# A change to a kernel

A Trainium2 kernel in raw Bass. Each change is traced through the code before it is run; then its result is given, and at the end why.

## The inputs

From the reference program:

~~~python
kernel_name = 'mk_dlrm_tower_d1_rec_r8_64daf3'
~~~

The reference program's inputs, by name, type and shape:

~~~text
r_dense_output: float32 [2048, 128]
ids: int32 [2048, 26]
tbl_0: float32 [12500, 128]
tbl_1: float32 [1250, 128]
tbl_2: float32 [125000, 128]
tbl_3: float32 [1000, 128]
tbl_4: float32 [12500, 128]
tbl_5: float32 [1000, 128]
tbl_6: float32 [1000, 128]
tbl_7: float32 [1000, 128]
tbl_8: float32 [1000, 128]
tbl_9: float32 [1250, 128]
tbl_10: float32 [1250, 128]
tbl_11: float32 [1000, 128]
tbl_12: float32 [12500, 128]
tbl_13: float32 [12500, 128]
tbl_14: float32 [1250, 128]
tbl_15: float32 [1000, 128]
tbl_16: float32 [12500, 128]
tbl_17: float32 [12500, 128]
tbl_18: float32 [1000, 128]
tbl_19: float32 [1250, 128]
tbl_20: float32 [1000, 128]
tbl_21: float32 [12500, 128]
tbl_22: float32 [1250, 128]
tbl_23: float32 [12500, 128]
tbl_24: float32 [1250, 128]
tbl_25: float32 [1250, 128]
W_top1: float32 [607, 512]
b_top1: float32 [512]
W_top2: float32 [512, 256]
b_top2: float32 [256]
W_top3: float32 [256, 1]
~~~

## The kernel

This version passes the check below.

~~~python
from contextlib import ExitStack
import concourse.bass as bass
import numpy as np
from concourse import mybir
P = 128
B, D = 2048, 128
TABLES = 26
SLOTS = TABLES + 1
TILES = B // P
BLOCK_TILES = 4
BLOCKS = TILES // BLOCK_TILES
BLOCK = BLOCK_TILES * P
PAIR = 2 * P
ONEHOT_TABLES = [3, 5, 6, 7, 8, 11, 15]
GATHERED = [t for t in range(TABLES) if t not in ONEHOT_TABLES]
ONE, GATH = len(ONEHOT_TABLES), len(GATHERED)
SLOT_TABLES = GATHERED + ONEHOT_TABLES
VOCAB = 1000
CHUNKS = 8
CHUNK_ROWS = VOCAB // CHUNKS
HALF = CHUNKS // 2
HALVES = 2
ONEHOT_BUFFERS = 3
UNITS_OH = 2 * ONE
FILLS = UNITS_OH // 2
START_FILLS = (ONE + 1) // 2 + 1
HALF_BUFFER = [n % ONEHOT_BUFFERS for n in range(HALVES * UNITS_OH - 1)] + [1]
assert ONE == 7 and ONEHOT_BUFFERS == 3, "the order of the steps below counts on it"
def half_buffer(n):
    return HALF_BUFFER[n % len(HALF_BUFFER)]
def since_reuse(n):
    return next(d for d in range(1, len(HALF_BUFFER)) if half_buffer(n - d) == half_buffer(n))
TR_SLOTS = 1 + GATH
TR_GROUPS = [range(s, min(s + 4, TR_SLOTS)) for s in range(0, TR_SLOTS, 4)]
SHARE = 4
SIDE = SLOTS - 1
ROWS = SLOTS * SHARE - 1
COPIES = [(j, SLOTS * j // 64 * 64, SLOTS * j + SIDE) for j in reversed(range(SHARE))]
QUADS = P // SHARE
GRAM_UNIT = 8
UNITS = QUADS // GRAM_UNIT
COPY_WAITS = (SHARE - 1) * UNITS * BLOCK_TILES
PAIRS = SLOTS * (SLOTS - 1) // 2
COLUMNS = -(-(PAIRS + 1) // 3) * 3
KP = COLUMNS // 3
H1, H2 = 512, 256
N1 = H1 // P
PARTS = {False: {1: (0, BLOCK_TILES)}, True: {1: (0, BLOCK_TILES)}}
PAIR_UNITS = 4
SPLIT_PRODUCTS = [(0, 0), (1, 0), (0, 1)]
BANKS = 3
def turns(last):
    single, double = [], []
    for h in range(2):
        v = h * ONE
        gathers = not (last and h == 1)
        single += [("slots", 2 * h, g) for g in range(len(TR_GROUPS))]
        single += [("onehot", v + x) for x in range(3) if gathers]
        single += [("slots", 2 * h + 1, g) for g in range(len(TR_GROUPS))]
        top = h in PARTS[last]
        single += [("onehot", v + x) for x in range(3, ONE - 1 if top else ONE) if gathers]
        double += [("gram", t, u) for t in (2 * h, 2 * h + 1) for u in range(UNITS)]
        if top:
            first, tiles = PARTS[last][h]
            single += [("pairsT", first, k) for k in range(3)]
            single += [("onehot", v + ONE - 1)] if gathers else []
            single += [("h2", first, m) for m in range(tiles // 2)]
            double += [("pairs", first, n) for n in range(PAIR_UNITS)] + [("h1", first, n) for n in range(2)]
    mailboxes = {f"bank{k}": single[k::BANKS] for k in range(BANKS)}
    return mailboxes | {f"banks{k}": double[k::2] for k in range(2)}
USES = {last: turns(last) for last in (False, True)}
MAILBOXES = list(USES[False])
MAILBOX_OF = {last: {use: m for m in MAILBOXES for use in USES[last][m]} for last in (False, True)}
START_USES = {m: len(range(int(m[-1]), ONE, BANKS)) if m.startswith("bank") and m[:5] != "banks" else 0
              for m in MAILBOXES}
def pair_base(g):
    return g * (g - 1) // 2
def unit_slots(n):
    slots = list(range(8 * n + 1, min(8 * n + 9, SLOTS)))
    half = len(slots) // 2
    return [(g, k if k < half else 4 + k - half) for k, g in enumerate(slots)]
def build(nc, dense, ids, ids_t, tables, w1, w2, b2, w3, y):
    f32, f32r, f16, i32 = mybir.dt.float32, mybir.dt.float32r, mybir.dt.float16, mybir.dt.int32
    ALU = mybir.AluOpType
    ACT = mybir.ActivationFunctionType
    dense_v = dense.rearrange("(p t) d -> p t d", t=TILES)
    ids_v = ids.rearrange("(p t) f -> p t f", t=TILES)
    ctx = ExitStack()
    with ctx:
        def sb(name, shape, dt=f32):
            return ctx.enter_context(nc.sbuf_tensor(name, shape, dt))
        def sem(name):
            return ctx.enter_context(nc.semaphore(name))
        emb = sb("emb", [P, BLOCK_TILES, TR_SLOTS, D])
        emb_t = sb("emb_t", [P, 2, P, SLOTS])
        staged = sb("staged", [P, 2, P, ONE])
        ids_sb = sb("ids_sb", [P, BLOCK_TILES, TABLES], i32)
        hi = sb("hi", [CHUNK_ROWS, ONE, CHUNKS, D], f32r)
        lo = sb("lo", [CHUNK_ROWS, ONE, CHUNKS, D], f32r)
        onehot = sb("onehot", [CHUNK_ROWS, ONEHOT_BUFFERS, HALF, PAIR], f32r)
        ids_f = sb("ids_f", [ONE, B], f16)
        pick = sb("pick", [ONE, ONE], f16)
        row_i = sb("row_i", [P, CHUNKS], i32)
        row_f = sb("row_f", [P, CHUNKS])
        ident = sb("ident", [P, P])
        gram = sb("gram", [P, BLOCK_TILES, QUADS, SIDE])
        pairs = sb("pairs", [P, SHARE, COLUMNS])
        top_in = sb("top_in", [P, 4, 2, BLOCK], f32r)
        w1_sb = [sb(f"w1_{part}", [P, 4, H1], f32r) for part in ("hi", "lo")]
        w2_sb = [sb(f"w2_{part}", [P, N1, H2], f32r) for part in ("hi", "lo")]
        w3_sb = sb("w3_sb", [P, H2])
        b2_sb = sb("b2_sb", [P, H2])
        y_block = sb("y_block", [P, BLOCK_TILES])
        y_sb = sb("y_sb", [P, TILES])
        dense_in = [top_in[:, 0, a, :] for a in range(2)]
        pairs_in = [top_in[0:KP, 1:4, a, :] for a in range(2)]
        h1_in = [[top_in[:, k, a, :] for k in (1, 2, 0, 3)] for a in range(2)]
        h2 = pairs[:, 0:BLOCK_TILES, 0:H2]
        emb_t_row = emb_t[:, :, :, :].rearrange("p a b c -> p (a b c)")
        in_emb_t = BLOCK_TILES // 2 * P * SLOTS // (CHUNKS * D)
        raw_rows = [emb_t_row[:, k * CHUNKS * D:(k + 1) * CHUNKS * D] for k in range(in_emb_t)]
        raw_rows.append(pairs[:, :, :].rearrange("p j n -> p (j n)")[:, 0:CHUNKS * D])
        raw = [rows[0:CHUNK_ROWS, :].rearrange("p (c d) -> p c d", c=CHUNKS) for rows in raw_rows]
        ids_raw = gram[0:ONE, :, :, :].bitcast(i32).rearrange("p t q g -> p (t q g)")[:, 0:B]
        w2_raw = gram[:, :, :, :].rearrange("p t q g -> p (t q g)")[:, B:B + N1 * H2].rearrange("p (k n) -> p k n", k=N1)
        w1_raw = emb[:, 3, :, :].rearrange("p s d -> p (s d)")[:, 0:5 * H1].rearrange("p (k n) -> p k n", k=5)
        bank_ps = [ctx.enter_context(nc.psum_tensor(f"bank_ps{k}", [P, 4, P], f32)) for k in range(BANKS)]
        ids_ps = ctx.enter_context(nc.psum_tensor("ids_ps", [P, 2, PAIR], f32))
        gram_ps = [ctx.enter_context(nc.psum_tensor(f"gram_ps{k}", [P, GRAM_UNIT, P], f32)) for k in range(2)]
        ids_ready = [sem(f"ids_ready{i}") for i in range(BLOCK_TILES)]
        dense_ready = [sem(f"dense_ready{i}") for i in range(BLOCK_TILES)]
        gathered = [sem(f"gathered{i}") for i in range(BLOCK_TILES)]
        raw_ready = [sem(f"raw_ready{k}") for k in range(ONE)]
        ids_t_ready = sem("ids_t_ready")
        w1_ready = sem("w1_ready")
        w2_ready = sem("w2_ready")
        vectors_ready = sem("vectors_ready")
        hi_made = sem("hi_made")
        lo_made = sem("lo_made")
        ids_f_made = sem("ids_f_made")
        zeroed = sem("zeroed")
        consts_made = sem("consts_made")
        rows_made = sem("rows_made")
        columns_made = sem("columns_made")
        w1_summed = sem("w1_summed")
        act_copied = sem("act_copied")
        dve_copied = sem("dve_copied")
        w_hi_made = sem("w_hi_made")
        w_lo_made = sem("w_lo_made")
        dense_hi_made = sem("dense_hi_made")
        dense_lo_made = sem("dense_lo_made")
        pairs_hi_made = sem("pairs_hi_made")
        h1_hi_made = sem("h1_hi_made")
        ids_spread = sem("ids_spread")
        onehot_ready = sem("onehot_ready")
        onehot_used = sem("onehot_used")
        moved = sem("moved")
        h2_biased = sem("h2_biased")
        h2_folded = sem("h2_folded")
        y_ready = sem("y_ready")
        y_stored = sem("y_stored")
        gather_begun, spread_begun = sem("gather_begun"), sem("spread_begun")
        full = {m: sem(f"{m}_full") for m in MAILBOXES}
        taken = {m: sem(f"{m}_taken") for m in MAILBOXES}
        takers = {m: 2 if m.startswith("banks") else 1 for m in MAILBOXES}
        def wait_full(eng, at, use):
            b, last = at
            m = MAILBOX_OF[last][use]
            filled = [[x for x in USES[z][m] if x[0] != "onehot"] for z in (False, last)]
            eng.wait_ge(full[m], b * len(filled[0]) + (filled[1].index(use) + 1))
        def takes(at, use, more):
            b, last = at
            m = MAILBOX_OF[last][use]
            return b * (takers[m] * len(USES[False][m])) \
                + takers[m] * (START_USES[m] + USES[last][m].index(use) + more)
        def wait_empty(eng, at, use):
            eng.wait_ge(taken[MAILBOX_OF[at[1]][use]], takes(at, use, 1))
        def wait_taken(eng, at, use):
            eng.wait_ge(taken[MAILBOX_OF[at[1]][use]], takes(at, use, 2))
        def halves(at, v):
            return at[0] * (HALVES * UNITS_OH) + HALVES * (ONE + v)
        def bank(at, use):
            m = MAILBOX_OF[at[1]][use]
            return bank_ps[int(m[-1])], full[m], taken[m]
        def banks(at, use):
            m = MAILBOX_OF[at[1]][use]
            return gram_ps[int(m[-1])], full[m], taken[m]
        def row(ps):
            return ps.rearrange("n g c -> n (g c)")
        block = ctx.enter_context(nc.Block())
        def load_raw(eng, k):
            table = tables[ONEHOT_TABLES[k]].rearrange("(p c) d -> p c d", c=CHUNKS)
            for rows in (slice(0, 112), slice(112, CHUNK_ROWS)):
                eng.dma_start(raw[k][rows, :, :], table[rows, :, :]).then_inc(raw_ready[k], 16)
        @block.sync
        def _(sp):
            def load_tile(t, i):
                sp.dma_start(ids_sb[:, i:i + 1, :], ids_v[:, bass.ds(t, 1), :]).then_inc(ids_ready[i], 16)
                sp.dma_start(emb[:, i, 0:1, :], dense_v[:, bass.ds(t, 1), :]).then_inc(dense_ready[i], 16)
            load_tile(0, 0)
            for k in range(1, ONE):
                load_raw(sp, k)
            load_tile(1, 1)
            sp.dma_start(w2_raw, w2.rearrange("(k p) n -> p k n", p=P)).then_inc(w2_ready, 16)
            sp.dma_start(b2_sb[:, :], b2.rearrange("(a n) -> a n", a=1).to_broadcast([P, H2])).then_inc(vectors_ready, 16)
            sp.dma_start(w3_sb[:, :], w3.rearrange("(a n) o -> a (n o)", a=1).to_broadcast([P, H2]))\
              .then_inc(vectors_ready, 16)
            sp.dma_start(w1_raw[:, 3, :], w1[0:D, :]).then_inc(w1_ready, 16)
            sp.dma_start(w1_raw[:, 4, :], w1[D + COLUMNS:D + COLUMNS + D, :]).then_inc(w1_ready, 16)
            sp.dma_start(w1_raw[0:KP, 0:3, :], w1[D:D + COLUMNS, :].rearrange("(k p) n -> p k n", p=KP))\
              .then_inc(w1_ready, 16)
            load_tile(2, 2)
            sp.wait_ge(w_hi_made, 3)
            sp.wait_ge(w_lo_made, 3)
            load_tile(3, 3)
            with sp.Fori(1, BLOCKS) as b:
                for i in range(BLOCK_TILES):
                    wait_taken(sp, (b - 1, False), ("slots", i, len(TR_GROUPS) - 1))
                    load_tile(b * BLOCK_TILES + i, i)
            sp.wait_ge(y_ready, BLOCKS - 1 + len(PARTS[True]))
            sp.dma_start(y.rearrange("(p t) o -> p (t o)", t=TILES), y_sb[:, :]).then_inc(y_stored, 16)
            sp.wait_ge(y_stored, 16)
        @block.gpsimd
        def _(pool):
            pool.memset(ident[:, :], 0.0).then_inc(zeroed, 1)
            pool.memset(pick[:, :], 0.0).then_inc(zeroed, 1)
            pool.iota(row_i[:, :], pattern=[[1, CHUNKS]], base=0, channel_multiplier=CHUNKS).then_inc(consts_made, 1)
            pool.wait_ge(zeroed, 2)
            pool.affine_select(out=ident[:, :], in_=ident[:, :], compare_op=ALU.not_equal, fill=1.0, base=0,
                               pattern=[[-1, P]], channel_multiplier=1).then_inc(consts_made, 1)
            pool.affine_select(out=pick[:, :], in_=pick[:, :], compare_op=ALU.not_equal, fill=1.0, base=0,
                               pattern=[[-1, ONE]], channel_multiplier=1).then_inc(consts_made, 1)
            with pool.Fori(0, BLOCKS) as b:
                for i in range(BLOCK_TILES):
                    pool.wait_ge(ids_ready[i], b * 16 + 16)
                    pool.sem_inc(gather_begun, 1)
                    for s, t in enumerate(GATHERED):
                        pool.indirect_dma_start(
                            emb[:, i, 1 + s, :], None, tables[t],
                            bass.IndirectOffsetOnAxis(ap=ids_sb[:, i, t:t + 1], axis=0),
                        ).then_inc(gathered[i], 16)
        @block.scalar
        def _(act):
            act.dma_start(ids_raw, ids_t).then_inc(ids_t_ready, 16)
            load_raw(act, 0)
            for k in range(ONE):
                act.wait_ge(raw_ready[k], 32)
                act.activation(hi[:, k, :, :], raw[k], ACT.Copy).then_inc(hi_made, 1)
            def stage(ps, u, free):
                act.activation(staged[:, :, :, u], ps[:, 0:2, :], ACT.Copy).then_inc(free, 1)
            for u in range(ONE):
                act.wait_ge(onehot_used, HALVES * (u + 1))
                stage(bank_ps[u % BANKS], u, taken[f"bank{u % BANKS}"])
                if u == 3:
                    act.wait_ge(w2_ready, 16)
                    act.activation(w2_sb[0][:, :, :], w2_raw, ACT.Copy).then_inc(w_hi_made, 1)
                if u == 4:
                    act.wait_ge(w1_ready, 3 * 16)
                    act.activation(w1_sb[0][0:KP, 0:3, :], w1_raw[0:KP, 0:3, :], ACT.Copy).then_inc(w_hi_made, 1)
                if u == 5:
                    act.wait_ge(w1_summed, 1)
                    act.activation(w1_sb[0][:, 3, :], w1_raw[:, 3, :], ACT.Copy).then_inc(w_hi_made, 1)
            act.wait_ge(taken[f"bank{(ONE - 1) % BANKS}"], 1 + ONE // BANKS)
            act.wait_ge(columns_made, 1)
            def run_block(at):
                def take_onehot(v):
                    ps, _, free = bank(at, ("onehot", v))
                    act.wait_ge(onehot_used, halves(at, v + 1))
                    stage(ps, v % ONE, free)
                def move_staged(i):
                    act.activation(emb_t[:, i % 2, :, TR_SLOTS:SLOTS], staged[:, i % 2, :, :], ACT.Copy)\
                       .then_inc(moved, 1)
                def take_slots(i):
                    for g, slots in enumerate(TR_GROUPS):
                        use = ("slots", i, g)
                        ps, _, free = bank(at, use)
                        wait_full(act, at, use)
                        n = len(slots)
                        act.activation(emb_t[:, i % 2, :, slots[0]:slots[0] + n],
                                       ps[:, 0:n, :].rearrange("d f p -> d p f"), ACT.Copy).then_inc(free, 1)
                def take_gram(i, u):
                    use = ("gram", i, u)
                    ps, _, free = banks(at, use)
                    wait_full(act, at, use)
                    for n, (j, start, end) in enumerate(COPIES):
                        if n:
                            last.then_inc(act_copied, 1)
                            act.wait_ge(act_copied, at[0] * COPY_WAITS + ((i * UNITS + u) * (SHARE - 1) + n))
                        last = act.activation(gram[start:end, i, u * GRAM_UNIT:u * GRAM_UNIT + GRAM_UNIT // 2, :],
                                              ps[start:end, 0:GRAM_UNIT // 2, j * SIDE:(j + 1) * SIDE], ACT.Copy)
                    last.then_inc(free, 1)
                def take_pairs(first, tiles):
                    lanes = tiles * QUADS
                    for n in range(PAIR_UNITS):
                        use = ("pairs", first, n)
                        ps, _, free = banks(at, use)
                        wait_full(act, at, use)
                        for g, place in (x for x in unit_slots(n) if x[1] < 4):
                            last = act.activation(
                                pairs[0:lanes, :, pair_base(g):pair_base(g + 1)],
                                ps[0:lanes, place, 0:SHARE * SLOTS].rearrange("q (j f) -> q j f", j=SHARE)[:, :, 0:g], ACT.Copy)
                        last.then_inc(free, 1)
                def split_first_in(first, tiles):
                    lanes = tiles * QUADS
                    for k in range(3):
                        use = ("pairsT", first, k)
                        ps, _, _ = bank(at, use)
                        wait_full(act, at, use)
                        act.activation(pairs_in[0][:, k, 0:tiles * P].rearrange("k (q j) -> k q j", j=SHARE),
                                       ps[0:KP, :, 0:lanes].rearrange("k j q -> k q j"), ACT.Copy)\
                           .then_inc(pairs_hi_made, 1)
                def first_relu(first, tiles):
                    for n in range(2):
                        use = ("h1", first, n)
                        ps, _, _ = banks(at, use)
                        wait_full(act, at, use)
                        for k in range(2):
                            act.activation(h1_in[0][2 * n + k][:, 0:tiles * P],
                                           row(ps[:, 4 * k:4 * k + 4, :])[:, 0:tiles * P], ACT.Relu)\
                               .then_inc(h1_hi_made, 1)
                for h in range(2):
                    i, v = 2 * h, h * ONE
                    more = not (at[1] and h == 1)
                    top = h in PARTS[at[1]]
                    def gather(*units):
                        for x in units:
                            if more:
                                take_onehot(v + x)
                    def staged_all(u):
                        if u >= 0:
                            wait_taken(act, at, ("onehot", u))
                        else:
                            m = MAILBOX_OF[False]["onehot", UNITS_OH - 1]
                            uses = USES[False][m]
                            act.wait_ge(taken[m], at[0] * len(uses)
                                        + (START_USES[m] + uses.index(("onehot", UNITS_OH - 1)) + 2 - len(uses)))
                    if h == 0:
                        staged_all(-1)
                        move_staged(i)
                        move_staged(i + 1)
                    take_slots(i)
                    if h == 1:
                        move_staged(i + 1)
                    if more:
                        act.wait_ge(moved, at[0] * BLOCK_TILES + (i + 2))
                    gather(0)
                    take_gram(i, 0)
                    take_gram(i, 1)
                    if not more:
                        take_slots(i + 1)
                    gather(1)
                    take_gram(i, 2)
                    take_gram(i, 3)
                    gather(2)
                    if more:
                        take_slots(i + 1)
                    gather(3)
                    take_gram(i + 1, 0)
                    take_gram(i + 1, 1)
                    if not top:
                        gather(4)
                        take_gram(i + 1, 2)
                        gather(5, 6)
                        staged_all(v + 6)
                        move_staged(i + 2)
                        take_gram(i + 1, 3)
                    else:
                        part = PARTS[at[1]][h]
                        take_gram(i + 1, 2)
                        take_gram(i + 1, 3)
                        gather(4)
                        take_pairs(*part)
                        gather(5)
                        split_first_in(*part)
                        first_relu(*part)
                        gather(6)
            with act.Fori(0, BLOCKS - 1) as b:
                run_block((b, False))
            run_block((BLOCKS - 1, True))
        @block.vector
        def _(dve):
            dve.wait_ge(ids_t_ready, 16)
            dve.tensor_copy(ids_f[:, :], ids_raw).then_inc(ids_f_made, 1)
            dve.wait_ge(ids_f_made, 1)
            dve.wait_ge(consts_made, 3)
            dve.tensor_copy(row_f[:, :], row_i[:, :]).then_inc(rows_made, 1)
            dve.wait_ge(rows_made, 1)
            def make_onehot(k, s, n):
                dve.tensor_tensor(
                    onehot[:, half_buffer(n), :, :],
                    ids_ps[0:CHUNK_ROWS, k, :].unsqueeze(1).to_broadcast([CHUNK_ROWS, HALF, PAIR]),
                    row_f[0:CHUNK_ROWS, s * HALF:(s + 1) * HALF].unsqueeze(2)
                    .to_broadcast([CHUNK_ROWS, HALF, PAIR]),
                    ALU.is_equal).then_inc(onehot_ready, 1)
            for u in range(ONE):
                dve.wait_ge(hi_made, u + 1)
                dve.tensor_tensor(lo[:, u, :, :], raw[u], hi[:, u, :, :].bitcast(f32), ALU.subtract)\
                   .then_inc(lo_made, 1)
                dve.wait_ge(ids_spread, u // 2 + 1)
                for s in range(HALVES):
                    n = HALVES * u + s
                    place = HALVES * (UNITS_OH - ONE) + n
                    if n >= since_reuse(place):
                        dve.wait_ge(onehot_used, n + 1 - since_reuse(place))
                    make_onehot(u % 2, s, place)
                if u == 4:
                    dve.wait_ge(w1_ready, 3 * 16)
                    dve.tensor_tensor(w1_raw[:, 3, :], w1_raw[:, 3, :], w1_raw[:, 4, :], ALU.add).then_inc(w1_summed, 1)
            dve.wait_ge(lo_made, ONE)
            dve.memset(pairs[:, :, PAIRS:PAIRS + 1], 1.0)
            dve.memset(pairs[:, :, PAIRS + 1:COLUMNS], 0.0).then_inc(columns_made, 1)
            def next_onehot(at, v, s):
                if v >= (ONE if at[1] else UNITS_OH + 2):
                    return
                if v % 2 == 0 and s == 0:
                    dve.wait_ge(ids_spread, at[0] * FILLS + (START_FILLS + v // 2))
                dve.wait_ge(onehot_used, halves(at, v) + (s + 1 - since_reuse(HALVES * v + s)))
                make_onehot(v % 2, s, HALVES * v + s)
            next_onehot((0, False), 0, 0)
            next_onehot((0, False), 0, 1)
            dve.wait_ge(w_hi_made, 1)
            dve.tensor_tensor(w2_sb[1][:, :, :], w2_raw, w2_sb[0][:, :, :].bitcast(f32), ALU.subtract)\
               .then_inc(w_lo_made, 1)
            next_onehot((0, False), 1, 0)
            dve.wait_ge(w_hi_made, 2)
            dve.tensor_tensor(w1_sb[1][0:KP, 0:3, :], w1_raw[0:KP, 0:3, :], w1_sb[0][0:KP, 0:3, :].bitcast(f32),
                              ALU.subtract).then_inc(w_lo_made, 1)
            dve.wait_ge(w_hi_made, 3)
            dve.wait_ge(w1_summed, 1)
            dve.tensor_tensor(w1_sb[1][:, 3, :], w1_raw[:, 3, :], w1_sb[0][:, 3, :].bitcast(f32), ALU.subtract)\
               .then_inc(w_lo_made, 1)
            dve.wait_ge(vectors_ready, 2 * 16)
            def run_block(at):
                def take_gram(i, u):
                    use = ("gram", i, u)
                    ps, _, free = banks(at, use)
                    wait_full(dve, at, use)
                    for n, (j, start, end) in enumerate(COPIES):
                        if n:
                            last.then_inc(dve_copied, 1)
                            dve.wait_ge(dve_copied, at[0] * COPY_WAITS + ((i * UNITS + u) * (SHARE - 1) + n))
                        last = dve.tensor_copy(gram[start:end, i, u * GRAM_UNIT + GRAM_UNIT // 2:(u + 1) * GRAM_UNIT, :],
                                               ps[start:end, GRAM_UNIT // 2:GRAM_UNIT, j * SIDE:(j + 1) * SIDE])
                    last.then_inc(free, 1)
                def split_dense(i):
                    wait_taken(dve, at, ("slots", i, 0))
                    cols = slice(i * P, (i + 1) * P)
                    dve.tensor_copy(dense_in[0][:, cols], emb_t[:, i % 2, :, 0]).then_inc(dense_hi_made, 1)
                    dve.wait_ge(dense_hi_made, at[0] * BLOCK_TILES + (i + 1))
                    dve.tensor_tensor(dense_in[1][:, cols], emb_t[:, i % 2, :, 0],
                                      dense_in[0][:, cols].bitcast(f32), ALU.subtract).then_inc(dense_lo_made, 1)
                def take_pairs(first, tiles):
                    lanes = tiles * QUADS
                    for n in range(PAIR_UNITS):
                        use = ("pairs", first, n)
                        ps, _, free = banks(at, use)
                        wait_full(dve, at, use)
                        for g, place in (x for x in unit_slots(n) if x[1] >= 4):
                            last = dve.tensor_copy(
                                pairs[0:lanes, :, pair_base(g):pair_base(g + 1)],
                                ps[0:lanes, place, 0:SHARE * SLOTS].rearrange("q (j f) -> q j f", j=SHARE)[:, :, 0:g])
                        last.then_inc(free, 1)
                def split_first_in(first, tiles):
                    lanes = tiles * QUADS
                    for k in range(3):
                        ps, _, free = bank(at, ("pairsT", first, k))
                        dve.wait_ge(pairs_hi_made, at[0] * 3 + (3 * (first // 2 if at[1] else 0) + k + 1))
                        hi_part, lo_part = (pairs_in[a][:, k, 0:tiles * P].rearrange("k (q j) -> k q j", j=SHARE)
                                            for a in range(2))
                        dve.tensor_tensor(lo_part, ps[0:KP, :, 0:lanes].rearrange("k j q -> k q j"),
                                          hi_part.bitcast(f32), ALU.subtract).then_inc(free, 1)
                def first_relu(first, tiles):
                    for n in range(2):
                        ps, _, free = banks(at, ("h1", first, n))
                        for k in range(2):
                            dve.wait_ge(h1_hi_made, at[0] * 4 + (4 * (first // 2 if at[1] else 0) + 2 * n + k + 1))
                            last = dve.scalar_tensor_tensor(
                                h1_in[1][2 * n + k][:, 0:tiles * P], row(ps[:, 4 * k:4 * k + 4, :])[:, 0:tiles * P],
                                0.0, h1_in[0][2 * n + k][:, 0:tiles * P].bitcast(f32), ALU.max, ALU.subtract)
                        last.then_inc(free, 2)
                def last_layers(first, tiles):
                    for m in range(tiles // 2):
                        use = ("h2", first, m)
                        ps, _, free = bank(at, use)
                        wait_full(dve, at, use)
                        dve.wait_ge(h2_folded, at[0] * BLOCK_TILES + (first + 1))
                        dve.tensor_tensor(h2[:, 2 * m:2 * m + 2, :], ps[:, :, :].rearrange("p (t a) c -> p t (a c)", t=2),
                                          b2_sb[:, :].unsqueeze(1).to_broadcast([P, 2, H2]), ALU.add).then_inc(free, 1)
                    for m in range(tiles // 2):
                        wait_taken(dve, at, ("h2", first, m))
                        for k in range(2):
                            tile = first + 2 * m + k
                            dve.scalar_tensor_tensor(h2[:, 2 * m + k, :], h2[:, 2 * m + k, :], 0.0, w3_sb[:, :],
                                                     ALU.max, ALU.mult,
                                                     accum_out=y_block[:, tile:tile + 1]).then_inc(h2_folded, 1)
                    dve.wait_ge(h2_folded, at[0] * BLOCK_TILES + (first + tiles + 1))
                    dve.tensor_copy(y_sb[:, bass.ds(at[0] * BLOCK_TILES + first, tiles)],
                                    y_block[:, first:first + tiles]).then_inc(y_ready, 1)
                for h in range(2):
                    i, v = 2 * h, h * ONE
                    more = not (at[1] and h == 1)
                    top = h in PARTS[at[1]]
                    def make(*which):
                        for x, s in which:
                            if more:
                                next_onehot(at, v + x, s)
                    split_dense(i)
                    if h == 0:
                        make((1, 1))
                    else:
                        make((1, 0), (1, 1))
                    take_gram(i, 0)
                    make((2, 0))
                    take_gram(i, 1)
                    make((2, 1))
                    if h == 0:
                        make((3, 0))
                    take_gram(i, 2)
                    take_gram(i, 3)
                    if h == 1:
                        make((3, 0))
                    make((3, 1))
                    split_dense(i + 1)
                    make((4, 0))
                    if not top:
                        make((4, 1))
                        take_gram(i + 1, 0)
                        make((5, 0))
                        take_gram(i + 1, 1)
                        make((5, 1))
                        take_gram(i + 1, 2)
                        make((6, 0), (6, 1), (7, 0))
                        take_gram(i + 1, 3)
                        make((7, 1))
                    else:
                        part = PARTS[at[1]][h]
                        take_gram(i + 1, 0)
                        make((4, 1))
                        take_gram(i + 1, 1)
                        take_gram(i + 1, 2)
                        make((5, 0))
                        take_gram(i + 1, 3)
                        make((5, 1))
                        take_pairs(*part)
                        make((6, 0), (6, 1))
                        split_first_in(*part)
                        make((7, 0))
                        first_relu(*part)
                        make((7, 1))
                        last_layers(*part)
                        make((8, 0))
            dve.sem_inc(h2_folded, 1)
            with dve.Fori(0, BLOCKS - 1) as b:
                run_block((b, False))
            run_block((BLOCKS - 1, True))
        @block.tensor
        def _(pe):
            for m in MAILBOXES:
                pe.sem_inc(taken[m], takers[m])
            pe.wait_ge(consts_made, 3)
            pe.wait_ge(ids_f_made, 1)
            def spread(k, table, pair):
                return pe.matmul(ids_ps[:, k, :], pick[:, table:table + 1].to_broadcast([ONE, P]), ids_f[:, bass.ds(pair * PAIR, PAIR)],
                                 start=True, stop=True)
            def multiply(ps, u, n):
                for s in range(HALVES):
                    for c in range(HALF):
                        for part in (hi, lo):
                            chunk = s * HALF + c
                            last = pe.matmul(row(ps[:, 0:2, :]), part[:, u, chunk, :],
                                             onehot[:, half_buffer(n + s), c, :],
                                             start=chunk == 0 and part is hi, stop=chunk == CHUNKS - 1 and part is lo)
                    last.then_inc(onehot_used, 1)
                    if s == 0:
                        yield
            for u in range(ONE):
                if u == 0:
                    spread(0, 0, 0)
                    spread(1, 1, 0).then_inc(ids_spread, 1)
                elif u % 2 and u + 1 < ONE:
                    pe.wait_ge(onehot_ready, HALVES * (u + 1))
                    for k in range(2):
                        if u + 1 + k < ONE:
                            last = spread(k, u + 1 + k, 0)
                    last.then_inc(ids_spread, 1)
                pe.wait_ge(lo_made, u + 1)
                pe.wait_ge(taken[f"bank{u % BANKS}"], u // BANKS + 1)
                pe.wait_ge(onehot_ready, HALVES * u + 1)
                for _ in multiply(bank_ps[u % BANKS], u, HALVES * (UNITS_OH - ONE + u)):
                    pe.wait_ge(onehot_ready, HALVES * u + 2)
            pe.wait_ge(onehot_ready, HALVES * ONE)
            spread(0, 0, 1)
            spread(1, 1, 1).then_inc(ids_spread, 1)
            pe.wait_ge(columns_made, 1)
            def run_block(at):
                b, is_last = at
                def next_ids(v):
                    if is_last and v >= ONE:
                        return
                    pe.wait_ge(onehot_ready, halves(at, v))
                    pe.sem_inc(spread_begun, 1)
                    for k in range(1 if is_last and v + 1 >= ONE else 2):
                        last = spread(k, (v + k) % ONE, b * 2 + (1 + (v + k) // ONE))
                    last.then_inc(ids_spread, 1)
                def onehot_gather(v):
                    use = ("onehot", v)
                    wait_empty(pe, at, use)
                    pe.wait_ge(onehot_ready, halves(at, v) + 1)
                    for _ in multiply(bank(at, use)[0], v % ONE, HALVES * v):
                        pe.wait_ge(onehot_ready, halves(at, v) + 2)
                def transpose_tile(i):
                    pe.wait_ge(gathered[i], b * (16 * GATH) + 16 * GATH)
                    pe.wait_ge(dense_ready[i], b * 16 + 16)
                    for g, slots in enumerate(TR_GROUPS):
                        use = ("slots", i, g)
                        ps, ready, _ = bank(at, use)
                        wait_empty(pe, at, use)
                        for s in slots:
                            last = pe.transpose(ps[:, s - slots[0], :], emb[:, i, s, :], ident[:, :])
                        last.then_inc(ready, 1)
                def gram_products(i, u):
                    use = ("gram", i, u)
                    ps, ready, _ = banks(at, use)
                    if u == 0:
                        pe.wait_ge(w_lo_made, 1)
                        for g in range(len(TR_GROUPS))[-BANKS:]:
                            wait_taken(pe, at, ("slots", i, g))
                        pe.wait_ge(moved, b * BLOCK_TILES + i + 1)
                    wait_empty(pe, at, use)
                    for k in range(GRAM_UNIT):
                        first = (u * GRAM_UNIT + k) * SHARE
                        quad = emb_t[:, i % 2, first:first + SHARE, :]
                        last = pe.matmul(ps[0:ROWS, k, 0:SHARE * SIDE], quad.rearrange("d j f -> d (j f)")[:, 0:ROWS],
                                         quad[:, :, 1:SLOTS], start=True, stop=True)
                    last.then_inc(ready, 1)
                def turn_products(first, tiles):
                    for u in (UNITS - 2, UNITS - 1):
                        wait_taken(pe, at, ("gram", first + tiles - 1, u))
                    for n in range(PAIR_UNITS):
                        use = ("pairs", first, n)
                        ps, ready, _ = banks(at, use)
                        wait_empty(pe, at, use)
                        for g, place in unit_slots(n):
                            last = pe.transpose(
                                ps[0:tiles * QUADS, place, 0:ROWS],
                                gram[0:ROWS, first:first + tiles, :, g - 1].rearrange("f t q -> f (t q)"),
                                ident[0:ROWS, 0:ROWS])
                        last.then_inc(ready, 1)
                def turn_pairs(first, tiles):
                    lanes = tiles * QUADS
                    for n in (PAIR_UNITS - 2, PAIR_UNITS - 1):
                        wait_taken(pe, at, ("pairs", first, n))
                    for k in range(3):
                        use = ("pairsT", first, k)
                        ps, ready, _ = bank(at, use)
                        wait_empty(pe, at, use)
                        for j in range(SHARE):
                            last = pe.transpose(ps[0:KP, j, 0:lanes], pairs[0:lanes, j, k * KP:(k + 1) * KP],
                                                ident[0:lanes, 0:lanes])
                        last.then_inc(ready, 1)
                def first_layer(first, tiles):
                    cols = tiles * P
                    out = [row(banks(at, ("h1", first, n // 2))[0][:, 4 * (n % 2):4 * (n % 2) + 4, :])[:, 0:cols]
                           for n in range(N1)]
                    pe.wait_ge(w_lo_made, 3)
                    pe.wait_ge(dense_lo_made, b * BLOCK_TILES + (first + tiles))
                    for n in range(N1):
                        for w, x in SPLIT_PRODUCTS:
                            pe.matmul(out[n], w1_sb[w][:, 3, n * P:(n + 1) * P], dense_in[x][:, first * P:first * P + cols],
                                      start=(w, x) == (0, 0), stop=False)
                    for k in range(3):
                        wait_taken(pe, at, ("pairsT", first, k))
                        for n in range(N1):
                            for w, x in SPLIT_PRODUCTS:
                                last = pe.matmul(out[n], w1_sb[w][0:KP, k, n * P:(n + 1) * P],
                                                 pairs_in[x][:, k, 0:cols],
                                                 start=False, stop=k == 2 and (w, x) == SPLIT_PRODUCTS[-1])
                            if k == 2 and n % 2:
                                last.then_inc(banks(at, ("h1", first, n // 2))[1], 1)
                def second_layer(first, tiles):
                    for m in range(tiles // 2):
                        wait_empty(pe, at, ("h2", first, m))
                    for t in range(2):
                        for half in range(2):
                            if t == 0:
                                wait_taken(pe, at, ("h1", first, half))
                            for m in range(tiles // 2):
                                ps, ready, _ = bank(at, ("h2", first, m))
                                s = (2 * m + t) * P
                                for k in (2 * half, 2 * half + 1):
                                    for w, x in SPLIT_PRODUCTS:
                                        last = pe.matmul(row(ps[:, 2 * t:2 * t + 2, :]), h1_in[x][k][:, s:s + P],
                                                         w2_sb[w][:, k, :], start=k == 0 and (w, x) == (0, 0),
                                                         stop=k == N1 - 1 and (w, x) == SPLIT_PRODUCTS[-1])
                                if t == 1 and half == 1:
                                    last.then_inc(ready, 1)
                for h in range(2):
                    i, v = 2 * h, h * ONE
                    more = not (is_last and h == 1)
                    top = h in PARTS[is_last]
                    def gather(*units):
                        for x in units:
                            if more:
                                onehot_gather(v + x)
                    def ids(x, here=True):
                        if more and here:
                            next_ids(v + x)
                    transpose_tile(i)
                    ids(1, h == 1)
                    gather(0)
                    gram_products(i, 0)
                    ids(2, h == 0)
                    gram_products(i, 1)
                    if not more:
                        transpose_tile(i + 1)
                    gather(1)
                    gram_products(i, 2)
                    gram_products(i, 3)
                    gather(2)
                    ids(3, h == 1)
                    if more:
                        transpose_tile(i + 1)
                    ids(4, h == 0)
                    gather(3)
                    gram_products(i + 1, 0)
                    gram_products(i + 1, 1)
                    if not top:
                        gather(4)
                        gram_products(i + 1, 2)
                        ids(6)
                        gather(5, 6)
                        gram_products(i + 1, 3)
                    else:
                        part = PARTS[is_last][h]
                        gram_products(i + 1, 2)
                        ids(5, h == 1)
                        gram_products(i + 1, 3)
                        gather(4)
                        turn_products(*part)
                        gather(5)
                        turn_pairs(*part)
                        ids(7)
                        first_layer(*part)
                        gather(6)
                        second_layer(*part)
            with pe.Fori(0, BLOCKS - 1) as b:
                run_block((b, False))
            run_block((BLOCKS - 1, True))
def kernel(**inputs):
    import concourse.bacc as bacc
    from concourse.bass_utils import run_bass_kernel_spmd
    nc = bacc.Bacc("TRN2", target_bir_lowering=False, num_devices=1)
    arrays = {}
    def give(name, a):
        a = np.ascontiguousarray(a)
        arrays[name] = a
        return nc.dram_tensor(name, a.shape, mybir.dt.from_np(a.dtype), kind="ExternalInput").ap()
    ids = np.asarray(inputs["ids"])
    w1 = np.asarray(inputs["W_top1"])
    slot_feature = [0] + [1 + t for t in SLOT_TABLES]
    order = []
    for g in range(1, SLOTS):
        for f in range(g):
            i, j = sorted((slot_feature[f], slot_feature[g]))
            order.append(D + i * SLOTS - i * (i + 1) // 2 + j - i - 1)
    w1 = np.concatenate([w1[:D], w1[order], np.asarray(inputs["b_top1"])[None],
                         np.zeros((COLUMNS - PAIRS - 1, H1), w1.dtype), w1[D + PAIRS:]])
    ids_t = ids[:, ONEHOT_TABLES].reshape(P, TILES, ONE).transpose(2, 1, 0).reshape(ONE, B)
    args = [give("dense", inputs["r_dense_output"]), give("ids", ids), give("ids_t", ids_t)]
    args.append([give(f"table{t}", inputs[f"tbl_{t}"]) for t in range(TABLES)])
    args += [give("w1", w1), give("w2", inputs["W_top2"]),
             give("b2", inputs["b_top2"]), give("w3", inputs["W_top3"])]
    y = nc.dram_tensor("y", (B, 1), mybir.dt.float32, kind="ExternalOutput").ap()
    build(nc, *args, y)
    r = run_bass_kernel_spmd(nc, [arrays], core_ids=[0])
    return r.results[0]["y"]
~~~

## The check

Each version is built for the chip and then run in the instruction-level simulator with its race detector on. The run must end, and the outputs must be finite and agree with the reference within bounds. A version can fail by a data race, a semaphore race, a deadlock, NaN or inf, wrong values, a read of memory that it has not written, or a refusal by the build. The simulator fills memory that was never written with NaN and refuses most reads of bytes that still belong to an earlier tile. The race detector takes semaphore waits and drains, with what follows from them, as order. Queue order serves between TensorE's matmuls and transposes, except in the row-tile case below; on another engine it does not order a compute instruction's write after an earlier compute instruction's read, whatever the distance. It also counts as data races, when nothing orders them, two engines on one PSUM bank and 32-partition quadrant, reads included; two matmuls from different row tiles of one tiling mode into one bank and quadrant; and two Pool instructions in which different Q7 cores both read or both write the same 16 partitions, the cores being counted from each operand's start partition. A wait on an engine's compute instruction covers its earlier compute instructions. Most reads of SBUF or PSUM bytes last written under another tensor's name are refused, padding included.

## Change 1, to the kernel above

~~~diff
--- before.py
+++ after.py
@@ -45,7 +45,7 @@
 KP = COLUMNS // 3
 H1, H2 = 512, 256
 N1 = H1 // P
-PARTS = {False: {1: (0, BLOCK_TILES)}, True: {1: (0, BLOCK_TILES)}}
+PARTS = {False: {1: (0, BLOCK_TILES)}, True: {0: (0, 2), 1: (2, 2)}}
 PAIR_UNITS = 4
 SPLIT_PRODUCTS = [(0, 0), (1, 0), (0, 1)]
 BANKS = 3
~~~

### Trace

1. One hunk. `PARTS[True]` goes from `{1: (0, 4)}` to `{0: (0, 2), 1: (2, 2)}`. It changes `turns(True)`, so the mailbox orders of bank0-2 and banks0-1 in the last block. It also makes `top` true for h=0 in the last block on ACT, DVE and PE, with `part = (0, 2)`, then `(2, 2)` for h=1. Semaphores reached include `full`/`taken`, `ids_spread`, `moved`, `dense_lo_made`, `pairs_hi_made`, `h1_hi_made`, `h2_folded`, `y_ready`. Blocks 0-2 (`PARTS[False]`) are untouched.

2. Mailbox counts. TR_SLOTS = 20, giving 5 groups. `USES[False]` singles: 20 slots + 14 onehot + 3 pairsT + 2 h2 = 39, so 13 per bank; doubles 16 + 4 + 2 = 22, so 11 each. The last block has 20 + 7 + 6 + 2 = 35 singles and 16 + 12 = 28 doubles. Offsets in `takes` use b times the `False` length, which is unchanged. In the last block's h=0 the order becomes slots 0, onehot 0-2, slots 1, onehot 3-5, pairsT 0-2, onehot 6, h2 0. This agrees with the PE top branch: `gather(4)`, `turn_products`, `gather(5)`, `turn_pairs`, `first_layer`, `gather(6)`, `second_layer`. The mailboxes agree with the code.

3. Split waits. `3 * (first // 2 if at[1] else 0)` gives 0 for first=0 and 3 for first=2; the h1 form gives 0 and 4. These were written for two parts. `y_ready` is awaited at 3 + 2 = 5, and two last-layer calls would supply that. `h2_folded` at 12 + first + 1 also fits its initial increment. No fault here.

4. `ids_spread`: which branch refills the ids in h=0? Start: u=0, then u=1, 3, 5 give 4 fills, and one more after the loop makes START_FILLS = (7+1)//2 + 1 = 5. Each ordinary block: h=0 calls `ids(2, h == 0)`, `ids(4, h == 0)` and, under `if not top`, `ids(6)`; h=1 calls ids 1, 3, 5, 7. That is 7 = FILLS. Before block 3 the count is 5 + 21 = 26.

5. Block 3, h=0, now top. PE calls ids 2 and 4, so 28. The top branch has `ids(5, h == 1)`, which is off for h=0, and `ids(7)`, whose `if is_last and v >= ONE: return` exits with v = 7. `ids(6)` belongs to the branch not taken. The count stays at 28.

6. DVE in the same half reaches `make((6, 0), (6, 1))` after `take_pairs`. `next_onehot` with v = 6 passes the first test (6 < 7) and, v being even with s = 0, waits `ids_spread >= 3*7 + 5 + 3 = 29`. Could anything else increment it? PE's h=1 calls are all behind `more`, false in the last block, so none can.

7. Can the others get this far? DVE makes v=4 and v=5 before that point; onehot 5 half 1 is place 11, needing place 8 used, which PE supplies in `gather(4)`. PE's `gather(5)` has its halves, pairs are taken by both engines with lanes 64, and `turn_pairs` fills three different banks. ACT's `split_first_in` writes the three hi parts. Then PE's `first_layer` waits `wait_taken(pe, at, ("pairsT", first, 0))`, freed only by DVE's `split_first_in`, which stands after the blocked make. ACT waits in `first_relu` for h1 full. DVE, PE and ACT all stand still.

8. A second missing line: `staged_all(v + 6)` and `move_staged(i + 2)` are also under `if not top`. In block 3 ACT would give `moved` 12 + 2 in h=0 and one more from `move_staged(i + 1)` in h=1: 15. `gram_products(3, 0)` waits 12 + 3 + 1 = 16, so that would hang too. Before that, `gram_products(2, 0)` waits 15, met by tile 3's move, with tile 2's one-hot slots still holding tile 0's columns. Both lie behind the first stop.

9. Races before the stop? `pairs` lanes 0:64 and `top_in` columns 0:256 are parts of what the four-tile form wrote. PE's `turn_products` waits for `("gram", 1, 2)` and `("gram", 1, 3)` taken, counting both takers; those DVE takes follow the previous block's `last_layers` reads, and the pairs fills carry that order to ACT. The dense columns of tiles 0 and 1 are awaited by `dense_lo_made >= 12 + 2`. No earlier fault is found.

10. Ranking: the stop at `ids_spread >= 29` against a final 28 is certain on every schedule and comes before the `moved` hang and the stale tile. The forecast is a deadlock in the last block's first half.

Verdict before the run: it deadlocks (chance of passing: 2 in 100).

### Result

The version deadlocked.

~~~text
DeadlockException: Deadlock detected!
simulate(): machine quiescent with 52 timeline(s) still parked — deadlock:
  core 0 I-1018: parked on SemWait { wait: SyncWait { sync_type: semaphore, id: 152, ant_name: Some("banks0_full"), wait_mode: sem_ge_imm, wait_value: Some(40), wait_reg: None }, receive_overhead_ns: 8 }
  core 0 I-152: parked on SemWait { wait: SyncWait { sync_type: semaphore, id: 145, ant_name: Some("y_ready"), wait_mode: sem_ge_imm, wait_value: Some(5), wait_reg: None }, receive_overhead_ns: 0 }
  core 0 I-1821: parked on SemWait { wait: SyncWait { sync_type: semaphore, id: 139, ant_name: Some("ids_spread"), wait_mode: sem_ge_imm, wait_value: Some(29), wait_reg: None }, receive_overhead_ns: 11 }
[cut]
~~~

## Trying a fix

Steps 4 to 6 found it: `I-1821` is DVE's wait for `ids_spread` 29, against 28. `I-1018` waits for `banks0_full` 40 = 33 + 7, the first `h1` use; `y_ready` 5 follows. Step 8's missing `moved` and tile 2 staging need the same treatment in the top branch.

~~~diff
--- before.py
+++ after.py
@@ -375,4 +375,7 @@
                         first_relu(*part)
                         gather(6)
+                        if h == 0:
+                            staged_all(v + 6)
+                            move_staged(i + 2)
             with act.Fori(0, BLOCKS - 1) as b:
                 run_block((b, False))
@@ -740,5 +743,5 @@
                         gather(5)
                         turn_pairs(*part)
-                        ids(7)
+                        ids(7 if h else 6)
                         first_layer(*part)
                         gather(6)
~~~

The last block's h=0 now fills ids for unit 6, giving 29; its `onehot_ready` wait is already met by `gather(5)`. ACT moves tile 2 after unit 6 is staged, so `moved` reaches 15, then 16. Tile 0's products precede that write. The remaining risk is the two-tile form itself: `h2` sharing `pairs`, 64-lane transposes and reuse of `top_in`. The recounted waits order these, so a pass is likely. Chance of passing: 88 in 100.

The patched version passed the check.

The run confirms that the two hunks together end the deadlock and that the two-tile form passes the check; the patched version was not run on a chip. Neither hunk was tested alone. The patch cures the fault and keeps both entries of `PARTS[True]`, giving up no part of the change. By the code, the fill could also stand right after `gather(5)`, where its `onehot_ready` wait is already met.

## Why change 1 failed

The deciding rule comes from the code: a wait on `ids_spread` needs as many PE increments as it asks for, and the same holds for PE's waits on `moved` and ACT's moves. Before the change, the last block's h=0 took the `if not top` arm, whose `ids(6)` and `move_staged(i + 2)` supplied both. A chip would hang as well: by the code, no instruction raises `ids_spread` to the awaited count.

The trace in hindsight. Steps 4 to 6 decided it, and they hold. Step 7's picture of the stopped engines agrees with the printed waits for ACT and DVE; PE's place is read from the code.

Step 8's second fault recounts correctly, the stale tile 2 columns included. It was never seen in a run, since the machine stopped earlier; the patched version does not have it. The passing run also answers step 9 in the simulator: with both hunks applied, the two-tile parts raised no race there.

To carry over. When a constant moves a half of a block into the other arm of an `if`, list every semaphore increment and data move that stood only in the arm left behind, and recount each later wait against what remains.
